# A change to a kernel

A Trainium2 kernel in Tile for eight cores. Each change is traced through the code before it is run; then its result is given, and at the end why.

## The inputs

From the reference program:

~~~python
kernel_name = 'mk_macaron_d2_jaxref_r8_f5cf4f'
~~~

The reference program's inputs, by name, type and shape, before any split over the cores:

~~~text
L0_attn_x: bfloat16 [16, 256, 128]
L0_attn_Wqa: bfloat16 [128, 64]
L0_attn_Wqb: bfloat16 [64, 128]
L0_attn_Wkva: bfloat16 [128, 32]
L0_attn_Wkvb: bfloat16 [32, 64]
L0_attn_Wout: bfloat16 [128, 128]
L0_attn_bout: bfloat16 [128]
L0_ffn_w_gate: bfloat16 [352, 128]
L0_ffn_w_up: bfloat16 [352, 128]
L0_ffn_w_down: bfloat16 [128, 352]
L1_attn_Wqkv: bfloat16 [128, 384]
L1_attn_bqkv: bfloat16 [384]
L1_attn_Wout: bfloat16 [128, 128]
L1_attn_bout: bfloat16 [128]
L1_ffn_router_w: bfloat16 [8, 128]
L1_ffn_w_gate: bfloat16 [8, 128, 512]
L1_ffn_w_up: bfloat16 [8, 128, 512]
L1_ffn_w_down: bfloat16 [8, 512, 128]
~~~

## The kernel

This version passes the check below.

~~~python
import numpy as np
from concourse import mybir
import concourse.bass as bass
F32 = mybir.dt.float32
F32R = mybir.dt.float32r
F16 = mybir.dt.float16
BF16 = mybir.dt.bfloat16
I16 = mybir.dt.int16
OP = mybir.AluOpType
ACT = mybir.ActivationFunctionType
AX = mybir.AxisListType
def input_shard_spec():
    return {"L0_attn_x": (("core_a", "core_b", "hbm"), None, None)}
def _host_consts():
    d = 8
    inv_freq = (1.0 / 10000.0 ** (np.arange(0, d, 2, dtype=np.float32) / d)).astype(np.float32)
    t = np.arange(256, dtype=np.float32)
    fr = np.outer(t, inv_freq).astype(np.float32)
    cos, sin = np.cos(fr), np.sin(fr)
    tab = np.zeros((128, 2, 16), np.float32)
    for tt in range(2):
        c, s = cos[tt * 128:(tt + 1) * 128], sin[tt * 128:(tt + 1) * 128]
        tab[:, tt, 0:8:2] = c
        tab[:, tt, 1:8:2] = c
        tab[:, tt, 8:16:2] = -s
        tab[:, tt, 9:16:2] = s
    return tab.reshape(128, 32)
def kernel(tc, ins, outs):
    nc = tc.nc
    import ml_dtypes
    V, S, G, T = nc.vector, nc.scalar, nc.gpsimd, nc.tensor
    ident_d = nc.inline_tensor(np.eye(128, dtype=np.float32).astype(ml_dtypes.bfloat16), name="ident_c")
    identf_d = nc.inline_tensor(np.eye(128, dtype=np.float32), name="identf_c")
    identh_d = nc.inline_tensor(np.eye(128, dtype=np.float16), name="identh_c")
    rope_d = nc.inline_tensor(_host_consts(), name="rope_c")
    sel = np.zeros((8, 8, 128), np.float32)
    for e in range(8):
        sel[e, e, :] = 1.0
    sel_d = nc.inline_tensor(sel.reshape(8, 1024).astype(ml_dtypes.bfloat16), name="sel_c")
    kk, qq = np.meshgrid(np.arange(128), np.arange(128), indexing="xy")
    NEG = -30000.0
    msk = np.zeros((128, 2, 128), np.float32)
    msk[:, 0, :] = np.where(kk > qq, NEG, 0.0)
    msk[:, 1, :] = np.where(kk < qq, NEG, 0.0)
    msk_d = nc.inline_tensor(msk.reshape(128, 256), name="mask_c")
    import contextlib
    st = contextlib.ExitStack()
    with st:
        cp = st.enter_context(tc.sbuf_pool(name="const", bufs=1))
        wk = st.enter_context(tc.sbuf_pool(name="work", bufs=1))
        ps = st.enter_context(tc.psum_pool(name="psum", bufs=2))
        def sb(shape, dt, name):
            return cp.tile(shape, dt, name=name)
        x_bf = sb([128, 4, 128], BF16, "x_bf")
        nc.sync.dma_start(out=x_bf[:], in_=ins["L0_attn_x"].rearrange("b (t p) e -> p (b t) e", p=128))
        wgu_n = sb([88, 8, 128], BF16, "wgu_n")
        nc.scalar.dma_start(out=wgu_n[:, 0:4, :], in_=ins["L0_ffn_w_gate"].rearrange("(c p) h -> p c h", p=88))
        nc.scalar.dma_start(out=wgu_n[:, 4:8, :], in_=ins["L0_ffn_w_up"].rearrange("(c p) h -> p c h", p=88))
        wd_n = sb([128, 352], BF16, "wd_n")
        nc.sync.dma_start(out=wd_n[:], in_=ins["L0_ffn_w_down"][:, :])
        ident = sb([128, 128], BF16, "ident")
        nc.sync.dma_start(out=ident[:], in_=ident_d[:, :])
        identh = sb([128, 128], F16, "identh")
        nc.sync.dma_start(out=identh[:], in_=identh_d[:, :])
        identf = sb([128, 128], F32, "identf")
        nc.sync.dma_start(out=identf[:], in_=identf_d[:, :])
        rope = sb([128, 2, 16], F32, "rope")
        nc.sync.dma_start(out=rope[:], in_=rope_d[:, :].rearrange("p (t c) -> p t c", t=2))
        wqa = sb([128, 64], BF16, "wqa")
        nc.sync.dma_start(out=wqa[:], in_=ins["L0_attn_Wqa"][:, :])
        wqb = sb([64, 128], BF16, "wqb")
        nc.sync.dma_start(out=wqb[:], in_=ins["L0_attn_Wqb"][:, :])
        wkva = sb([128, 32], BF16, "wkva")
        nc.sync.dma_start(out=wkva[:], in_=ins["L0_attn_Wkva"][:, :])
        wkvb = sb([32, 64], BF16, "wkvb")
        nc.sync.dma_start(out=wkvb[:], in_=ins["L0_attn_Wkvb"][:, :])
        wo0 = sb([128, 128], BF16, "wo0")
        nc.sync.dma_start(out=wo0[:], in_=ins["L0_attn_Wout"][:, :])
        bo0 = sb([1, 128], BF16, "bo0")
        nc.sync.dma_start(out=bo0[:], in_=ins["L0_attn_bout"][None, :])
        wqkv1 = sb([128, 384], BF16, "wqkv1")
        nc.sync.dma_start(out=wqkv1[:], in_=ins["L1_attn_Wqkv"][:, :])
        bq1 = sb([1, 384], BF16, "bq1")
        nc.sync.dma_start(out=bq1[:], in_=ins["L1_attn_bqkv"][None, :])
        wo1 = sb([128, 128], BF16, "wo1")
        nc.sync.dma_start(out=wo1[:], in_=ins["L1_attn_Wout"][:, :])
        bo1 = sb([1, 128], BF16, "bo1")
        nc.sync.dma_start(out=bo1[:], in_=ins["L1_attn_bout"][None, :])
        rw = sb([8, 128], BF16, "rw")
        nc.sync.dma_start(out=rw[:], in_=ins["L1_ffn_router_w"][:, :])
        selt = sb([8, 8, 128], BF16, "selt")
        nc.sync.dma_start(out=selt[:], in_=sel_d[:, :].rearrange("k (e m) -> k e m", e=8))
        maskt = sb([128, 2, 128], F32, "maskt")
        nc.sync.dma_start(out=maskt[:], in_=msk_d[:, :].rearrange("p (t c) -> p t c", t=2))
        mwg = sb([128, 8, 512], BF16, "mwg")
        mwu = sb([128, 8, 512], BF16, "mwu")
        mwd = sb([128, 8, 4, 128], BF16, "mwd")
        for h in range(2):
            es = slice(4 * h, 4 * h + 4)
            nc.sync.dma_start(out=mwg[:, es, :], in_=ins["L1_ffn_w_gate"][es].rearrange("e k f -> k e f"))
            nc.sync.dma_start(out=mwu[:, es, :], in_=ins["L1_ffn_w_up"][es].rearrange("e k f -> k e f"))
            nc.sync.dma_start(out=mwd[:, es], in_=ins["L1_ffn_w_down"][es].rearrange("e (c p) d -> p e c d", p=128))
        ones = sb([128, 512], BF16, "ones")
        V.memset(ones[:], 1.0)
        nhalf = sb([128, 4], F32, "nhalf")
        V.memset(nhalf[:], -0.5)
        zrow = sb([1, 512], BF16, "zrow")
        V.memset(zrow[:], 0.0)
        def bc(ap, n):
            return ap.unsqueeze(len(ap.shape)).to_broadcast(list(ap.shape) + [n])
        def quant(src, dst, P, nb, tag, floor=1e-12, bufs=1):
            amax = wk.tile([128, nb], F32, name="q_amax", tag=tag + "a", bufs=bufs)[:P]
            V.tensor_reduce(out=amax, in_=src, axis=AX.X, op=OP.max, apply_absolute_value=True)
            V.tensor_scalar(out=amax, in0=amax, scalar1=1.0 / 6.0, scalar2=floor, op0=OP.mult, op1=OP.max)
            inv = wk.tile([128, nb], F32, name="q_inv", tag=tag + "i", bufs=bufs)[:P]
            V.tensor_scalar(out=inv, in0=amax, scalar1=1.0 + 2.0 ** -16, scalar2=None, op0=OP.mult)
            V.reciprocal(out=inv, in_=inv)
            xn = wk.tile([128, nb, 16], F32, name="q_xn", tag={"wq1": "P0", "wq2": "P1"}.get(tag, tag + "x"), bufs=bufs)[:P]
            V.tensor_tensor(out=xn, in0=src, in1=bc(inv, 16), op=OP.mult)
            m = wk.tile([128, nb, 16], BF16, name="q_m", tag=tag + "m", bufs=bufs)[:P]
            V.tensor_scalar(out=m.bitcast(I16), in0=xn.bitcast(I16)[:, :, 1::2], scalar1=0x7F80, scalar2=None, op0=OP.bitwise_and)
            V.tensor_scalar(out=m, in0=m, scalar1=1.0, scalar2=96.0, op0=OP.max, op1=OP.mult)
            t = wk.tile([128, nb, 16], BF16, name="q_t", tag=tag + "t", bufs=bufs)[:P]
            V.tensor_tensor(out=t, in0=xn, in1=m, op=OP.add)
            V.tensor_tensor(out=t, in0=t, in1=m, op=OP.subtract)
            V.tensor_tensor(out=dst, in0=t, in1=bc(amax, 16), op=OP.mult)
        wgu_q = sb([88, 8, 128], F32, "wgu_q")
        quant(wgu_n[:].rearrange("p c (b k) -> p (c b) k", k=16), wgu_q[:].rearrange("p c (b k) -> p (c b) k", k=16), 88, 64, "wq1", bufs=1)
        wd_q = sb([128, 352], BF16, "wd_q")
        quant(wd_n[:].rearrange("p (b k) -> p b k", k=16), wd_q[:].rearrange("p (b k) -> p b k", k=16), 128, 22, "wq2", bufs=1)
        wguT = sb([128, 2, 352], F32R, "wguT")
        for c in range(8):
            pt = ps.tile([128, 88], F32, name="pt", tag="big", bufs=3)
            T.transpose(pt[:], wgu_q[:, c, :], identf[:88, :88])
            S.copy(out=wguT[:, c // 4, (c % 4) * 88:(c % 4) * 88 + 88], in_=pt[:])
        wdT = sb([128, 3, 128], BF16, "wdT")
        CH = [(0, 128), (128, 128), (256, 96)]
        for c, (o, n) in enumerate(CH):
            pt = ps.tile([128, 128], BF16, name="pt", tag="big", bufs=3)
            T.transpose(pt[:n, :], wd_q[:, o:o + n], ident[:])
            S.copy(out=wdT[:n, c, :], in_=pt[:n, :])
        w0 = sb([128, 192], F32R, "w0")
        pt = ps.tile([128, 128], BF16, name="pt", tag="big", bufs=3)
        T.transpose(pt[:64, :], wqa[:], ident[:])
        wqaT = sb([64, 128], BF16, "wqaT")
        S.copy(out=wqaT[:], in_=pt[:64, :])
        pt = ps.tile([128, 128], BF16, name="pt", tag="big", bufs=3)
        T.transpose(pt[:32, :], wkva[:], ident[:])
        wkvaT = sb([32, 128], BF16, "wkvaT")
        S.copy(out=wkvaT[:], in_=pt[:32, :])
        pw = ps.tile([128, 512], F32, name="pw", tag="acc")
        T.matmul(pw[:, 0:128], wqaT[:], wqb[:], start=True, stop=True)
        S.copy(out=w0[:, 0:128], in_=pw[:, 0:128])
        pw = ps.tile([128, 512], F32, name="pw", tag="acc")
        T.matmul(pw[:, 0:64], wkvaT[:], wkvb[:], start=True, stop=True)
        S.copy(out=w0[:, 128:192].rearrange("p (c f) -> p f c", c=2), in_=pw[:, 0:64].rearrange("p (f c) -> p f c", c=2))
        wqk1 = sb([128, 2, 4, 4, 32], BF16, "wqk1")
        G.memset(wqk1[:], 0.0)
        bqk1 = sb([1, 2, 4, 4, 32], BF16, "bqk1")
        G.memset(bqk1[:], 0.0)
        for c in range(2):
            G.tensor_copy(out=wqk1[:, c, :, :, 0:8], in_=wqkv1[:, c * 128:(c + 1) * 128].rearrange("p (i j d) -> p i j d", i=4, j=4))
            G.tensor_copy(out=bqk1[:, c, :, :, 0:8], in_=bq1[:, c * 128:(c + 1) * 128].rearrange("p (i j d) -> p i j d", i=4, j=4))
        pb = ps.tile([128, 512], F32, name="pb", tag="acc")
        for c in range(2):
            for i in range(4):
                T.matmul(pb[:, c * 4 + i:c * 4 + i + 1], bqk1[:, c, i].rearrange("p j d -> p (j d)"), ones[0:1, 0:1], start=True, stop=True)
        bcol = sb([128, 8], F32, "bcol")
        V.tensor_copy(out=bcol[:], in_=pb[:, 0:8])
        pbv = ps.tile([128, 512], F32, name="pbv", tag="acc")
        T.matmul(pbv[:, 0:128], bq1[:, 256:384], ones[0:1, 0:128], start=True, stop=True)
        bvb = sb([128, 128], BF16, "bvb")
        V.tensor_copy(out=bvb[:], in_=pbv[:, 0:128])
        bout = sb([128, 2, 128], F32, "bout")
        pbo = ps.tile([128, 512], F32, name="pbo", tag="acc")
        T.matmul(pbo[:, 0:128], ones[0:1, 0:128], bo0[:], start=True, stop=True)
        V.tensor_copy(out=bout[:, 0, :], in_=pbo[:, 0:128])
        pbo = ps.tile([128, 512], F32, name="pbo", tag="acc")
        T.matmul(pbo[:, 0:128], ones[0:1, 0:128], bo1[:], start=True, stop=False)
        T.matmul(pbo[:, 0:128], bvb[:], wo1[:], start=False, stop=True)
        V.tensor_copy(out=bout[:, 1, :], in_=pbo[:, 0:128])
        pt = ps.tile([128, 128], BF16, name="pt", tag="big", bufs=3)
        T.transpose(pt[:, 0:8], rw[:], ident[:8, :8])
        rwT = sb([128, 8], BF16, "rwT")
        S.copy(out=rwT[:], in_=pt[:, 0:8])
        qpad = [sb([128, 2, 5, 4, 32], F16, f"qpad{b}") for b in range(2)]
        vaug0 = [sb([128, 2, 4, 9], F16, f"vaug0{b}") for b in range(2)]
        vaug1 = [sb([128, 2, 16, 9], F16, f"vaug1{b}") for b in range(2)]
        for b in range(2):
            G.memset(qpad[b][:], 0.0)
            G.memset(vaug0[b][:], 1.0)
            G.memset(vaug1[b][:], 1.0)
        lall = sb([128, 4, 32], F32, "lall")
        def wt(shape, dt, name, b, bufs=1):
            return wk.tile(shape, dt, name=name, tag=f"{name}{b}", bufs=bufs)
        def big(shape, dt, name):
            return ps.tile(shape, dt, name=name, tag="big", bufs=3)
        def acc(shape, dt, name):
            return ps.tile(shape, dt, name=name, tag="acc", bufs=2)
        def lnorm(xin, b, dt):
            stt = wt([128, 2, 6], F32, "ln_st", b)
            mv = wt([128, 2, 2], F32, "ln_mv", b)
            for i in range(2):
                V.bn_stats(out=stt[:, i, :], in_=xin[:, i, :])
            for i in range(2):
                V.bn_aggr(out=mv[:, i, :], in_=stt[:, i, :])
            rs = wt([128, 2], F32, "ln_rs", b)
            V.tensor_scalar(out=rs[:], in0=mv[:, :, 1], scalar1=1e-5, scalar2=None, op0=OP.add)
            G.tensor_tensor(out=rs[:], in0=rs[:], in1=nhalf[:, 0:2], op=OP.pow)
            xn = wt([128, 2, 128], dt, "ln_xn" + ("f" if dt == F32 else "b"), b)
            for i in range(2):
                V.tensor_scalar(out=xn[:, i, :], in0=xin[:, i, :], scalar1=mv[:, i, 0:1], scalar2=rs[:, i:i + 1], op0=OP.subtract, op1=OP.mult)
            return xn
        def transp(src, b, f32):
            pt = big([128, 256], F32 if f32 else BF16, "ptx")
            for i in range(2):
                T.transpose(pt[:, i * 128:(i + 1) * 128], src[:, i, :], identf[:] if f32 else ident[:])
            o = wt([128, 256], F32R if f32 else BF16, "xT" + ("f" if f32 else "b"), b)
            S.copy(out=o[:], in_=pt[:])
            return o
        def ffn(b, xin, xout):
            xn = lnorm(xin, b, F32)
            yield
            xq = wt([128, 2, 128], F32, "xq", b)
            quant(xn[:].rearrange("p n (b k) -> p (n b) k", k=16), xq[:].rearrange("p n (b k) -> p (n b) k", k=16), 128, 16, f"qx{b}")
            yield
            xqT = transp(xq, b, True)
            h = wt([128, 2, 352], F32, "ffn_h", b)
            for i in range(2):
                gu = big([128, 2, 512], F32, "gu")
                for c in range(2):
                    T.matmul(gu[:, c, 0:352], xqT[:, i * 128:(i + 1) * 128], wguT[:, c, :], start=True, stop=True)
                th = wt([128, 352], F32, "ffn_t", b, 2)
                S.activation(out=th[:], in_=gu[:, 0, 0:352], func=ACT.Tanh, scale=0.5)
                V.scalar_tensor_tensor(out=h[:, i, :], in0=th[:], scalar=1.0, in1=gu[:, 0, 0:352], op0=OP.add, op1=OP.mult)
                V.tensor_tensor(out=h[:, i, :], in0=h[:, i, :], in1=gu[:, 1, 0:352], op=OP.mult)
                yield
            hq = wt([128, 2, 352], BF16, "ffn_hq", b)
            hqT = wt([128, 2, 3, 128], BF16, "ffn_hqT", b)
            for i in range(2):
                quant(h[:, i].rearrange("p (b k) -> p b k", k=16), hq[:, i].rearrange("p (b k) -> p b k", k=16), 128, 22, f"qh{b}{i}", floor=2e-12)
                pt = big([128, 512], BF16, "pth")
                for c, (o, n) in enumerate(CH):
                    T.transpose(pt[:n, c * 128:(c + 1) * 128], hq[:, i, o:o + n], ident[:])
                S.copy(out=hqT[:, i, 0:2, :], in_=pt[:, 0:256].rearrange("p (c t) -> p c t", c=2))
                S.copy(out=hqT[:96, i, 2, :], in_=pt[:96, 256:384])
                y = acc([128, 128], F32, "ffn_y")
                for c, (o, n) in enumerate(CH):
                    T.matmul(y[:], hqT[:n, i, c, :], wdT[:n, c, :], start=(c == 0), stop=(c == 2))
                V.scalar_tensor_tensor(out=xout[:, i, :], in0=y[:], scalar=0.25, in1=xin[:, i, :], op0=OP.mult, op1=OP.add)
                yield
        def row_max(scores_for):
            mT = wk.tile([128, 4, 256], BF16, name="mT", tag="mT")
            for qb in range(2):
                mpad = wk.tile([128, 4, 4, 32], BF16, name="mpad", tag="mpad")
                V.memset(mpad[:], 0.0)
                mx = wk.tile([128, 4, 4], F32, name="mx", tag="mx")
                for i in range(4):
                    for j in range(4):
                        srow = wk.tile([128, 256], F32, name="srow", tag="srow", bufs=2)
                        nk = scores_for(qb, i, j, srow)
                        V.reduce_max(out=mx[:, i, j:j + 1], in_=srow[:, 0:nk], axis=AX.X)
                V.tensor_scalar(out=mpad[:, :, :, 0], in0=mx[:], scalar1=-1.0, scalar2=None, op0=OP.mult)
                pt = big([128, 512], BF16, "ptm")
                for i in range(4):
                    T.transpose(pt[:, i * 128:(i + 1) * 128], mpad[:, i].rearrange("p j d -> p (j d)"), ident[:])
                S.copy(out=mT[:, :, qb * 128:(qb + 1) * 128], in_=pt[:].rearrange("p (i q) -> p i q", i=4))
            return mT
        def out_proj(av, xb, xout, wo, b, slot):
            l = lall[:, slot, :]
            V.tensor_copy(out=l.rearrange("p (t h) -> p t h", t=2), in_=av[:, :, :, 8])
            r = wt([128, 32], F32, "rl", b)
            V.reciprocal(out=r[:], in_=l)
            O = wt([128, 2, 128], F16, "O", b)
            V.tensor_tensor(out=O[:].rearrange("p t (h d) -> p t h d", d=8), in0=av[:, :, :, 0:8], in1=bc(r[:].rearrange("p (t h) -> p t h", t=2), 8), op=OP.mult)
            pt = big([128, 256], F16, "pto")
            for t in range(2):
                T.transpose(pt[:, t * 128:(t + 1) * 128], O[:, t, :], identh[:])
            OT = wt([128, 256], F16, "OT", b)
            S.copy(out=OT[:], in_=pt[:])
            y = acc([128, 2, 128], F32, "yo")
            for t in range(2):
                T.matmul(y[:, t, :], OT[:, t * 128:(t + 1) * 128], wo[:], start=True, stop=True)
            V.tensor_tensor(out=xout, in0=y[:], in1=xb[:], op=OP.add)
        def attn0(b, xin, xout, safe):
            xn = lnorm(xin, b, F32)
            yield
            xnT = transp(xn, b, True)
            xb = wt([128, 2, 128], F32, "xb", b)
            G.tensor_tensor(out=xb[:], in0=xin, in1=bout[:, 0:1, :].to_broadcast([128, 2, 128]), op=OP.add)
            pq = acc([128, 2, 256], F32, "pq")
            for t in range(2):
                T.matmul(pq[:, t, 0:192], xnT[:, t * 128:(t + 1) * 128], w0[:], start=True, stop=True)
            yield
            r1 = wt([128, 2, 20, 8], F32, "rope1", b)
            r2 = wt([128, 2, 20, 8], F32, "rope2", b)
            qk = pq[:, :, 0:160].rearrange("p t (h d) -> p t h d", d=8)
            V.tensor_tensor(out=r1[:], in0=qk, in1=rope[:, :, 0:8].unsqueeze(2).to_broadcast([128, 2, 20, 8]), op=OP.mult)
            V.tensor_tensor(out=r2[:, :, :, 0:8:2], in0=qk[:, :, :, 1:8:2], in1=rope[:, :, 8:16:2].unsqueeze(2).to_broadcast([128, 2, 20, 4]), op=OP.mult)
            V.tensor_tensor(out=r2[:, :, :, 1:8:2], in0=qk[:, :, :, 0:8:2], in1=rope[:, :, 9:16:2].unsqueeze(2).to_broadcast([128, 2, 20, 4]), op=OP.mult)
            S.copy(out=vaug0[b][:, :, :, 0:8], in_=pq[:, :, 160:192].rearrange("p t (j d) -> p t j d", d=8))
            V.tensor_tensor(out=qpad[b][:, :, 4, :, 0:8], in0=r1[:, :, 16:20, :], in1=r2[:, :, 16:20, :], op=OP.add)
            QT = wt([128, 5, 256], F16, "QT0", b)
            for t in range(2):
                V.tensor_tensor(out=qpad[b][:, t, 0:4, :, 0:8].rearrange("p i j d -> p j i d"),
                                in0=r1[:, t, 0:16, :].rearrange("p (j i) d -> p j i d", j=4),
                                in1=r2[:, t, 0:16, :].rearrange("p (j i) d -> p j i d", j=4), op=OP.add)
                pt = big([128, 640], F16, "ptq")
                for i in range(5):
                    T.transpose(pt[:, i * 128:(i + 1) * 128], qpad[b][:, t, i].rearrange("p j d -> p (j d)"), identh[:])
                S.copy(out=QT[:, :, t * 128:(t + 1) * 128], in_=pt[:].rearrange("p (i q) -> p i q", i=5))
                yield
            sc = 8 ** -0.5
            mT = None
            if safe:
                def scores_for(qb, i, j, srow):
                    pS = big([128, 512], F32, "pS")
                    nk = 128 * (qb + 1)
                    T.matmul(pS[:, 0:nk], QT[32 * j:32 * j + 8, i, qb * 128:(qb + 1) * 128], QT[32 * j:32 * j + 8, 4, 0:nk], start=True, stop=True)
                    if qb:
                        V.tensor_copy(out=srow[:, 0:128], in_=pS[:, 0:128])
                    V.tensor_tensor(out=srow[:, qb * 128:qb * 128 + 128], in0=pS[:, qb * 128:qb * 128 + 128], in1=maskt[:, 0, :], op=OP.add)
                    return nk
                mT = row_max(scores_for)
            Pall = wt([128, 4, 4, 4, 128], BF16, "P", b)
            blocks = ((0, 0), (0, 1), (1, 1))
            for bi, (kb, qb) in enumerate(blocks):
                P = Pall[:, bi]
                for jj in range(2):
                    pS = big([128, 2, 512], F32, "sc0")
                    for j2 in range(2):
                        j = jj * 2 + j2
                        T.matmul(pS[:, j2, :], QT[32 * j:32 * j + 8, 4, kb * 128:(kb + 1) * 128], QT[32 * j:32 * j + 8, 0:4, qb * 128:(qb + 1) * 128], start=True, stop=not safe)
                        if safe:
                            T.matmul(pS[:, j2, :], ones[32 * j:32 * j + 1, 0:128], mT[32 * j:32 * j + 1, :, qb * 128:(qb + 1) * 128], start=False, stop=True)
                    S.activation(out=P[:, jj * 2:jj * 2 + 2].rearrange("p j i q -> p j (i q)"), in_=pS[:], func=ACT.Exp, scale=sc)
                    if kb == qb:
                        pp = P[:, jj * 2:jj * 2 + 2].rearrange("p j i q -> p (j i) q")
                        G.affine_select(out=pp, in_=pp, pattern=[[0, 8], [1, 128]], compare_op=OP.is_ge, fill=0.0, base=0, channel_multiplier=-1)
                    yield
            av = acc([128, 2, 16, 16], F32, "av")
            for j in range(4):
                for i in range(4):
                    h = 4 * j + i
                    T.matmul(av[:, 0, h, 0:9], Pall[:, 0, j, i, :], vaug0[b][:, 0, j, :], start=True, stop=True)
                    T.matmul(av[:, 1, h, 0:9], Pall[:, 1, j, i, :], vaug0[b][:, 0, j, :], start=True, stop=False)
                    T.matmul(av[:, 1, h, 0:9], Pall[:, 2, j, i, :], vaug0[b][:, 1, j, :], start=False, stop=True)
                yield
            out_proj(av, xb, xout, wo0, b, b)
            yield
        def attn1(b, xin, xout, safe):
            xn = lnorm(xin, b, BF16)
            yield
            xnT = transp(xn, b, False)
            xb = wt([128, 2, 128], F32, "xb", b)
            G.tensor_tensor(out=xb[:], in0=xin, in1=bout[:, 1:2, :].to_broadcast([128, 2, 128]), op=OP.add)
            QK = wt([128, 2, 4, 256], F16, "QK1", b)
            for c in (1, 0):
                pq = big([128, 4, 256], F32, "pq1")
                for i in range(4):
                    T.matmul(pq[:, i, :], wqk1[:, c, i].rearrange("p j d -> p (j d)"), xnT[:], start=True, stop=False)
                    T.matmul(pq[:, i, :], bqk1[:, c, i].rearrange("p j d -> p (j d)"), ones[0:1, 0:256], start=False, stop=True)
                (S.copy if c else V.tensor_copy)(out=QK[:, c], in_=pq[:])
            pv = acc([128, 2, 128], F32, "pv1")
            for t in range(2):
                T.matmul(pv[:, t, :], xnT[:, t * 128:(t + 1) * 128], wqkv1[:, 256:384], start=True, stop=True)
            V.tensor_copy(out=vaug1[b][:, :, :, 0:8], in_=pv[:].rearrange("p t (h d) -> p t h d", d=8))
            yield
            sc = float(np.float32(1.0 / np.sqrt(128)))
            mT = None
            if safe:
                def scores_for(qb, i, j, srow):
                    pS = big([128, 512], F32, "pS")
                    T.matmul(pS[:, 0:256], QK[32 * j:32 * j + 8, 0, i, qb * 128:(qb + 1) * 128], QK[32 * j:32 * j + 8, 1, i, :], start=True, stop=True)
                    V.tensor_copy(out=srow[:, qb * 128:qb * 128 + 128], in_=pS[:, qb * 128:qb * 128 + 128])
                    o = 128 * (1 - qb)
                    V.tensor_tensor(out=srow[:, o:o + 128], in0=pS[:, o:o + 128], in1=maskt[:, qb, :], op=OP.add)
                    return 256
                mT = row_max(scores_for)
            Pall = wt([128, 2, 4, 4, 256], BF16, "P", b)
            for i0 in range(0, 4, 2):
                for kb in range(2):
                    for jj in range(2):
                        pS = big([128, 2, 2, 256], F32, "sc1")
                        for di in range(2):
                            i = i0 + di
                            for j2 in range(2):
                                j = jj * 2 + j2
                                T.matmul(pS[:, j2, di, :], QK[32 * j:32 * j + 8, 1, i, kb * 128:(kb + 1) * 128], QK[32 * j:32 * j + 8, 0, i, :], start=True, stop=not safe)
                                if safe:
                                    T.matmul(pS[:, j2, di, :], ones[32 * j:32 * j + 1, 0:128], mT[32 * j:32 * j + 1, i, :], start=False, stop=True)
                        S.activation(out=Pall[:, kb, i0:i0 + 2, jj * 2:jj * 2 + 2, :].rearrange("p i j q -> p j i q"), in_=pS[:], func=ACT.Exp, scale=sc)
                        yield
                    ob = 1 - kb
                    pp = Pall[:, kb, i0:i0 + 2, :, ob * 128:(ob + 1) * 128].rearrange("p i j q -> p (i j) q")
                    sgn = 1 if kb == 0 else -1
                    G.affine_select(out=pp, in_=pp, pattern=[[0, 8], [-sgn, 128]], compare_op=OP.is_ge, fill=0.0, base=0, channel_multiplier=sgn)
            av = acc([128, 2, 16, 16], F32, "av")
            for h in range(16):
                i, j = h // 4, h % 4
                for qb in range(2):
                    for kb in range(2):
                        T.matmul(av[:, qb, h, 0:9], Pall[:, kb, i, j, qb * 128:(qb + 1) * 128], vaug1[b][:, kb, h, :], start=(kb == 0), stop=(kb == 1))
                if h % 4 == 3:
                    yield
            out_proj(av, xb, xout, wo1, b, 2 + b)
            yield
        def moe(b, xin, xout):
            xn = lnorm(xin, b, BF16)
            yield
            xnT = transp(xn, b, False)
            lg = big([128, 2, 8], F32, "lg")
            for i in range(2):
                T.matmul(lg[:, i, :], xnT[:, i * 128:(i + 1) * 128], rwT[:], start=True, stop=True)
            l = wt([128, 2, 8], F32, "l", b)
            V.tensor_copy(out=l[:], in_=lg[:])
            top = wt([128, 2, 8], F32, "top", b)
            for i in range(2):
                V.max(out=top[:, i, :], in_=l[:, i, :])
            sm = wt([128, 2], F32, "sm", b)
            V.tensor_tensor(out=sm[:], in0=top[:, :, 0], in1=top[:, :, 1], op=OP.add)
            d = wt([128, 2, 8], F32, "d", b)
            V.scalar_tensor_tensor(out=d[:], in0=l[:], scalar=2.0, in1=bc(sm[:], 8), op0=OP.mult, op1=OP.subtract)
            th = wt([128, 2, 8], F32, "th", b)
            S.activation(out=th[:], in_=d[:], func=ACT.Tanh, scale=0.5)
            mk = wt([128, 2, 8], F32, "mk", b)
            V.tensor_tensor(out=mk[:], in0=l[:], in1=top[:, :, 1:2].to_broadcast([128, 2, 8]), op=OP.is_ge)
            cw = wt([128, 2, 8], BF16, "cw", b)
            V.scalar_tensor_tensor(out=cw[:], in0=th[:], scalar=1.0, in1=mk[:], op0=OP.add, op1=OP.mult)
            pc = big([128, 256], BF16, "pc")
            for i in range(2):
                T.transpose(pc[:8, i * 128:(i + 1) * 128], cw[:, i, :], ident[:])
            cwT = wt([8, 256], BF16, "cwT", b)
            V.tensor_copy(out=cwT[:], in_=pc[:8, :])
            yield
            y = acc([128, 256], F32, "moe_y")
            T.matmul(y[:], zrow[:, 0:128], zrow[:, 0:256], start=True, stop=False, skip_group_check=True)
            xs = wt([128, 8, 256], BF16, "xs", b)
            for e in range(8):
                if e % 4 == 0:
                    pcb = big([128, 4, 256], F32, "pcb")
                    for k in range(4):
                        T.matmul(pcb[:, k, :], selt[:, e + k, :], cwT[:], start=True, stop=True)
                    V.tensor_tensor(out=xs[:, e:e + 4, :], in0=pcb[:], in1=xnT[:].unsqueeze(1).to_broadcast([128, 4, 256]), op=OP.mult)
                for c2 in range(2):
                    gu = big([128, 2, 2, 256], F32, "gum")
                    for c in range(2):
                        cc = (c2 * 2 + c) * 128
                        T.matmul(gu[:, 0, c, :], mwg[:, e, cc:cc + 128], xnT[:], start=True, stop=True)
                    for c in range(2):
                        cc = (c2 * 2 + c) * 128
                        T.matmul(gu[:, 1, c, :], mwu[:, e, cc:cc + 128], xs[:, e, :], start=True, stop=True)
                    sl = wt([128, 2, 256], BF16, "sl", b, 3)
                    S.activation(out=sl[:], in_=gu[:, 0], func=ACT.Silu)
                    h = wt([128, 2, 256], BF16, "hm", b, 3)
                    V.tensor_tensor(out=h[:], in0=sl[:], in1=gu[:, 1], op=OP.mult)
                    for c in range(2):
                        for i in range(2):
                            T.matmul(y[:, i * 128:(i + 1) * 128], h[:, c, i * 128:(i + 1) * 128], mwd[:, e, c2 * 2 + c, :], start=False, stop=(e == 7 and c2 == 1 and c == 1), skip_group_check=True)
                    yield
            V.scalar_tensor_tensor(out=xout, in0=y[:].rearrange("p (n d) -> p n d", n=2), scalar=0.25, in1=xin, op0=OP.mult, op1=OP.add)
            yield
        def run(*gens):
            live = [(g if isinstance(g, tuple) else (g, 1)) for g in gens]
            while live:
                nxt = []
                for g, n in live:
                    ok = True
                    for _ in range(n):
                        try:
                            next(g)
                        except StopIteration:
                            ok = False
                            break
                    if ok:
                        nxt.append((g, n))
                live = nxt
        xr = [sb([128, 4, 128], F32, f"xr{i}") for i in range(5)]
        fin = sb([128, 4, 128], BF16, "fin")
        def sl_(t, b):
            return t[:, 2 * b:2 * b + 2, :]
        def seq(*gs):
            for g in gs:
                yield from g
        def trunk(safe):
            F1 = [ffn(b, sl_(x_bf, b), sl_(xr[0], b)) for b in range(2)]
            A0 = [attn0(b, sl_(xr[0], b), sl_(xr[1], b), safe) for b in range(2)]
            F2 = [ffn(b, sl_(xr[1], b), sl_(xr[2], b)) for b in range(2)]
            M1 = [moe(b, sl_(xr[2], b), sl_(xr[3], b)) for b in range(2)]
            A1 = [attn1(b, sl_(xr[3], b), sl_(xr[4], b), safe) for b in range(2)]
            M2 = [moe(b, sl_(xr[4], b), sl_(fin, b)) for b in range(2)]
            if safe:
                for b in range(2):
                    run(seq(F1[b], A0[b], F2[b], M1[b], A1[b], M2[b]))
                return
            run(F1[0])
            run((A0[0], 2), F1[1])
            run((A0[1], 2), F2[0])
            run((M1[0], 2), F2[1])
            run(M1[1])
            run(A1[0], A1[1])
            run(M2[0], M2[1])
        trunk(False)
        okt = sb([128, 128], F32, "okt")
        okl = sb([128, 1], F32, "okl")
        lf = lall[:].rearrange("p s c -> p (s c)")
        V.tensor_scalar(out=okt[:], in0=lf, scalar1=1e-25, scalar2=None, op0=OP.is_ge)
        V.scalar_tensor_tensor(out=okt[:], in0=lf, scalar=1e25, in1=okt[:], op0=OP.is_le, op1=OP.mult)
        V.tensor_reduce(out=okl[:], in_=okt[:], axis=AX.X, op=OP.min)
        pk = big([128, 512], F32, "pk")
        onesf = sb([128, 1], F32, "onesf")
        V.memset(onesf[:], 1.0)
        T.matmul(pk[0:1, 0:1], okl[:], onesf[:], start=True, stop=True)
        nok = sb([1, 1], mybir.dt.int32, "nok")
        V.tensor_copy(out=nok[:], in_=pk[0:1, 0:1])
        cnt = nc.values_load(nok[0:1, 0:1], min_val=0, max_val=128)
        with tc.If(cnt < 128):
            trunk(True)
        every = sb([128, 8, 512], BF16, "every")
        with tc.collective(replica_groups=[list(range(8))], shared_outs=[every[:]], sems=1) as cc:
            (recv,) = cc.sems
            cc.remote_dma_broadcast_einops(every[:], fin[:].rearrange("p n d -> p (n d)"), remote_sem=recv, repeat="R p f -> S p R f")
            cc.wait_inc(recv, 16, acquire=[every[:]])
        ov = outs[0].rearrange("(r b) (t p) e -> p r b t e", r=8, p=128)
        for r in range(8):
            eng = nc.sync if r % 2 else nc.scalar
            eng.dma_start(out=ov[:, r], in_=every[:, r, :].rearrange("p (b t e) -> p b t e", b=2, t=2))
~~~

## The check

Each version is built for the chip and then run in the instruction-level simulator with its race detector on. The run must end, and the outputs must be finite and agree with the reference within bounds. A version can fail by a data race, a semaphore race, a deadlock, NaN or inf, wrong values, a read of memory that it has not written, or a refusal by the build. The simulator fills memory that was never written with NaN and refuses most reads of bytes that still belong to an earlier tile. Tile gives a tile its slot at its first write; tiles of one tag take their slots in the order in which the code first writes them, while other ready work may be reordered; a deadlock over slots is found when the kernel is built.

## Change 1, to the kernel above

~~~diff
--- before.py
+++ after.py
@@ -88,8 +88,9 @@
         nc.sync.dma_start(out=bo1[:], in_=ins["L1_attn_bout"][None, :])
         rw = sb([8, 128], BF16, "rw")
         nc.sync.dma_start(out=rw[:], in_=ins["L1_ffn_router_w"][:, :])
-        selt = sb([8, 8, 128], BF16, "selt")
-        nc.sync.dma_start(out=selt[:], in_=sel_d[:, :].rearrange("k (e m) -> k e m", e=8))
+        selt = sb([128, 8, 128], BF16, "selt")
+        G.memset(selt[:], 0.0)
+        nc.sync.dma_start(out=selt[0:8], in_=sel_d[:, :].rearrange("k (e m) -> k e m", e=8))
         maskt = sb([128, 2, 128], F32, "maskt")
         nc.sync.dma_start(out=maskt[:], in_=msk_d[:, :].rearrange("p (t c) -> p t c", t=2))
         mwg = sb([128, 8, 512], BF16, "mwg")
@@ -104,7 +105,7 @@
         V.memset(ones[:], 1.0)
         nhalf = sb([128, 4], F32, "nhalf")
         V.memset(nhalf[:], -0.5)
-        zrow = sb([1, 512], BF16, "zrow")
+        zrow = sb([128, 256], BF16, "zrow")
         V.memset(zrow[:], 0.0)
         def bc(ap, n):
             return ap.unsqueeze(len(ap.shape)).to_broadcast(list(ap.shape) + [n])
@@ -156,17 +157,11 @@
         S.copy(out=w0[:, 128:192].rearrange("p (c f) -> p f c", c=2), in_=pw[:, 0:64].rearrange("p (f c) -> p f c", c=2))
         wqk1 = sb([128, 2, 4, 4, 32], BF16, "wqk1")
         G.memset(wqk1[:], 0.0)
-        bqk1 = sb([1, 2, 4, 4, 32], BF16, "bqk1")
+        bqk1 = sb([128, 2, 4, 4, 32], BF16, "bqk1")
         G.memset(bqk1[:], 0.0)
         for c in range(2):
             G.tensor_copy(out=wqk1[:, c, :, :, 0:8], in_=wqkv1[:, c * 128:(c + 1) * 128].rearrange("p (i j d) -> p i j d", i=4, j=4))
-            G.tensor_copy(out=bqk1[:, c, :, :, 0:8], in_=bq1[:, c * 128:(c + 1) * 128].rearrange("p (i j d) -> p i j d", i=4, j=4))
-        pb = ps.tile([128, 512], F32, name="pb", tag="acc")
-        for c in range(2):
-            for i in range(4):
-                T.matmul(pb[:, c * 4 + i:c * 4 + i + 1], bqk1[:, c, i].rearrange("p j d -> p (j d)"), ones[0:1, 0:1], start=True, stop=True)
-        bcol = sb([128, 8], F32, "bcol")
-        V.tensor_copy(out=bcol[:], in_=pb[:, 0:8])
+            G.tensor_copy(out=bqk1[0:1, c, :, :, 0:8], in_=bq1[:, c * 128:(c + 1) * 128].rearrange("p (i j d) -> p i j d", i=4, j=4))
         pbv = ps.tile([128, 512], F32, name="pbv", tag="acc")
         T.matmul(pbv[:, 0:128], bq1[:, 256:384], ones[0:1, 0:128], start=True, stop=True)
         bvb = sb([128, 128], BF16, "bvb")
@@ -190,7 +185,15 @@
             G.memset(qpad[b][:], 0.0)
             G.memset(vaug0[b][:], 1.0)
             G.memset(vaug1[b][:], 1.0)
+        cwTs = [sb([128, 256], BF16, f"cwT{b}") for b in range(2)]
+        for b in range(2):
+            G.memset(cwTs[b][:], 0.0)
         lall = sb([128, 4, 32], F32, "lall")
+        log = {}
+        def note(key, ins):
+            log.setdefault(key, []).append(ins)
+        def after(x, y):
+            tc.add_manual_dep(x.ins, y.ins.name, mybir.DependencyInfo(mybir.DependencyClass.NoSync, mybir.DependencyReason.DATA), reason="table order")
         def wt(shape, dt, name, b, bufs=1):
             return wk.tile(shape, dt, name=name, tag=f"{name}{b}", bufs=bufs)
         def big(shape, dt, name):
@@ -333,7 +336,7 @@
                         T.matmul(pS[:, j2, :], QT[32 * j:32 * j + 8, 4, kb * 128:(kb + 1) * 128], QT[32 * j:32 * j + 8, 0:4, qb * 128:(qb + 1) * 128], start=True, stop=not safe)
                         if safe:
                             T.matmul(pS[:, j2, :], ones[32 * j:32 * j + 1, 0:128], mT[32 * j:32 * j + 1, :, qb * 128:(qb + 1) * 128], start=False, stop=True)
-                    S.activation(out=P[:, jj * 2:jj * 2 + 2].rearrange("p j i q -> p j (i q)"), in_=pS[:], func=ACT.Exp, scale=sc)
+                    note(("a0", b, safe), S.activation(out=P[:, jj * 2:jj * 2 + 2].rearrange("p j i q -> p j (i q)"), in_=pS[:], func=ACT.Exp, scale=sc))
                     if kb == qb:
                         pp = P[:, jj * 2:jj * 2 + 2].rearrange("p j i q -> p (j i) q")
                         G.affine_select(out=pp, in_=pp, pattern=[[0, 8], [1, 128]], compare_op=OP.is_ge, fill=0.0, base=0, channel_multiplier=-1)
@@ -359,7 +362,7 @@
                 pq = big([128, 4, 256], F32, "pq1")
                 for i in range(4):
                     T.matmul(pq[:, i, :], wqk1[:, c, i].rearrange("p j d -> p (j d)"), xnT[:], start=True, stop=False)
-                    T.matmul(pq[:, i, :], bqk1[:, c, i].rearrange("p j d -> p (j d)"), ones[0:1, 0:256], start=False, stop=True)
+                    T.matmul(pq[:, i, :], bqk1[:, c, i].rearrange("p j d -> p (j d)"), ones[:, 0:256], start=False, stop=True)
                 (S.copy if c else V.tensor_copy)(out=QK[:, c], in_=pq[:])
             pv = acc([128, 2, 128], F32, "pv1")
             for t in range(2):
@@ -389,7 +392,7 @@
                                 T.matmul(pS[:, j2, di, :], QK[32 * j:32 * j + 8, 1, i, kb * 128:(kb + 1) * 128], QK[32 * j:32 * j + 8, 0, i, :], start=True, stop=not safe)
                                 if safe:
                                     T.matmul(pS[:, j2, di, :], ones[32 * j:32 * j + 1, 0:128], mT[32 * j:32 * j + 1, i, :], start=False, stop=True)
-                        S.activation(out=Pall[:, kb, i0:i0 + 2, jj * 2:jj * 2 + 2, :].rearrange("p i j q -> p j i q"), in_=pS[:], func=ACT.Exp, scale=sc)
+                        note(("a1", b, safe), S.activation(out=Pall[:, kb, i0:i0 + 2, jj * 2:jj * 2 + 2, :].rearrange("p i j q -> p j i q"), in_=pS[:], func=ACT.Exp, scale=sc))
                         yield
                     ob = 1 - kb
                     pp = Pall[:, kb, i0:i0 + 2, :, ob * 128:(ob + 1) * 128].rearrange("p i j q -> p (i j) q")
@@ -405,7 +408,7 @@
                     yield
             out_proj(av, xb, xout, wo1, b, 2 + b)
             yield
-        def moe(b, xin, xout):
+        def moe(b, xin, xout, key):
             xn = lnorm(xin, b, BF16)
             yield
             xnT = transp(xn, b, False)
@@ -430,11 +433,11 @@
             pc = big([128, 256], BF16, "pc")
             for i in range(2):
                 T.transpose(pc[:8, i * 128:(i + 1) * 128], cw[:, i, :], ident[:])
-            cwT = wt([8, 256], BF16, "cwT", b)
-            V.tensor_copy(out=cwT[:], in_=pc[:8, :])
+            cwT = cwTs[b]
+            V.tensor_copy(out=cwT[0:8, :], in_=pc[:8, :])
             yield
             y = acc([128, 256], F32, "moe_y")
-            T.matmul(y[:], zrow[:, 0:128], zrow[:, 0:256], start=True, stop=False, skip_group_check=True)
+            T.matmul(y[:], ident[:], zrow[:], start=True, stop=False, skip_group_check=True)
             xs = wt([128, 8, 256], BF16, "xs", b)
             for e in range(8):
                 if e % 4 == 0:
@@ -451,7 +454,7 @@
                         cc = (c2 * 2 + c) * 128
                         T.matmul(gu[:, 1, c, :], mwu[:, e, cc:cc + 128], xs[:, e, :], start=True, stop=True)
                     sl = wt([128, 2, 256], BF16, "sl", b, 3)
-                    S.activation(out=sl[:], in_=gu[:, 0], func=ACT.Silu)
+                    note((key, b), S.activation(out=sl[:], in_=gu[:, 0], func=ACT.Silu))
                     h = wt([128, 2, 256], BF16, "hm", b, 3)
                     V.tensor_tensor(out=h[:], in0=sl[:], in1=gu[:, 1], op=OP.mult)
                     for c in range(2):
@@ -486,9 +489,9 @@
             F1 = [ffn(b, sl_(x_bf, b), sl_(xr[0], b)) for b in range(2)]
             A0 = [attn0(b, sl_(xr[0], b), sl_(xr[1], b), safe) for b in range(2)]
             F2 = [ffn(b, sl_(xr[1], b), sl_(xr[2], b)) for b in range(2)]
-            M1 = [moe(b, sl_(xr[2], b), sl_(xr[3], b)) for b in range(2)]
+            M1 = [moe(b, sl_(xr[2], b), sl_(xr[3], b), ("m1", safe)) for b in range(2)]
             A1 = [attn1(b, sl_(xr[3], b), sl_(xr[4], b), safe) for b in range(2)]
-            M2 = [moe(b, sl_(xr[4], b), sl_(fin, b)) for b in range(2)]
+            M2 = [moe(b, sl_(xr[4], b), sl_(fin, b), ("m2", safe)) for b in range(2)]
             if safe:
                 for b in range(2):
                     run(seq(F1[b], A0[b], F2[b], M1[b], A1[b], M2[b]))
@@ -497,24 +500,32 @@
             run((A0[0], 2), F1[1])
             run((A0[1], 2), F2[0])
             run((M1[0], 2), F2[1])
-            run(M1[1])
-            run(A1[0], A1[1])
-            run(M2[0], M2[1])
+            run(A1[0], M1[1])
+            run((A1[1], 1), (M2[0], 2))
+            flag()
+            run(M2[1])
+            m1, m2 = ("m1", False), ("m2", False)
+            after(log[m1, 0][0], log["a0", 1, False][-1])
+            after(log[m1, 1][0], log["a1", 0, False][-1])
+            after(log["a1", 1, False][0], log[m1, 1][-1])
+            after(log[m2, 0][0], log["a1", 1, False][-1])
+        cntv = []
+        def flag():
+            okt = sb([128, 128], F32, "okt")
+            okl = sb([128, 1], F32, "okl")
+            lf = lall[:].rearrange("p s c -> p (s c)")
+            V.tensor_scalar(out=okt[:], in0=lf, scalar1=1e-25, scalar2=None, op0=OP.is_ge)
+            V.scalar_tensor_tensor(out=okt[:], in0=lf, scalar=1e25, in1=okt[:], op0=OP.is_le, op1=OP.mult)
+            V.tensor_reduce(out=okl[:], in_=okt[:], axis=AX.X, op=OP.min)
+            pk = big([128, 512], F32, "pk")
+            onesf = sb([128, 1], F32, "onesf")
+            V.memset(onesf[:], 1.0)
+            T.matmul(pk[0:1, 0:1], okl[:], onesf[:], start=True, stop=True)
+            nok = sb([1, 1], mybir.dt.int32, "nok")
+            V.tensor_copy(out=nok[:], in_=pk[0:1, 0:1])
+            cntv.append(nc.values_load(nok[0:1, 0:1], min_val=0, max_val=128))
         trunk(False)
-        okt = sb([128, 128], F32, "okt")
-        okl = sb([128, 1], F32, "okl")
-        lf = lall[:].rearrange("p s c -> p (s c)")
-        V.tensor_scalar(out=okt[:], in0=lf, scalar1=1e-25, scalar2=None, op0=OP.is_ge)
-        V.scalar_tensor_tensor(out=okt[:], in0=lf, scalar=1e25, in1=okt[:], op0=OP.is_le, op1=OP.mult)
-        V.tensor_reduce(out=okl[:], in_=okt[:], axis=AX.X, op=OP.min)
-        pk = big([128, 512], F32, "pk")
-        onesf = sb([128, 1], F32, "onesf")
-        V.memset(onesf[:], 1.0)
-        T.matmul(pk[0:1, 0:1], okl[:], onesf[:], start=True, stop=True)
-        nok = sb([1, 1], mybir.dt.int32, "nok")
-        V.tensor_copy(out=nok[:], in_=pk[0:1, 0:1])
-        cnt = nc.values_load(nok[0:1, 0:1], min_val=0, max_val=128)
-        with tc.If(cnt < 128):
+        with tc.If(cntv[0] < 128):
             trunk(True)
         every = sb([128, 8, 512], BF16, "every")
         with tc.collective(replica_groups=[list(range(8))], shared_outs=[every[:]], sems=1) as cc:
~~~

### Trace

1. Hunks in order.
- `selt` becomes [128, 8, 128] with `G.memset` and a DMA into rows 0:8.
- `zrow` becomes [128, 256].
- `bqk1` becomes 128 rows, with only row 0 filled by copies. The `pb`/`bcol` block goes (one "acc" tile fewer).
- `cwTs` (two constant tiles, zeroed) replace the work tile `cwT`. `log`, `note` and `after` are new.
- The Exp calls in `attn0` and `attn1` and the Silu in `moe` are recorded. The bias matmul in `attn1` takes `ones[:, 0:256]`.
- The opening matmul of `y` takes `ident[:]` and `zrow[:]`.
- `trunk` pairs `A1[0]` with `M1[1]` and `(A1[1], 1)` with `(M2[0], 2)`, calls `flag()` before `run(M2[1])`, and adds four manual edges. The check on `lall` moves into `flag`.

2. Widened operands: are all 128 rows written before they are read? `G.memset(selt[:], 0.0)` covers the tile and the DMA then writes rows 0:8; these overlap, so Tile orders them. `cwTs[b]` is zeroed whole and `V.tensor_copy(out=cwT[0:8, :], ...)` fills eight rows. The product over 128 rows therefore adds zeros only. `bqk1` is zeroed whole, row 0 gets the bias, and `ones` is [128, 512] of 1.0, so the bias row is unchanged. All values are finite, so no NaN times zero arises.

3. The `y` opener: `ident` is [128, 128] BF16 and `zrow` is [128, 256], giving [128, 256] of zeros with `start=True`. This sets the region exactly as before, one bank, one row of 1 KiB. It closes.

4. `bcol`: is it read anywhere after its removal? No printed line reads it. Removing one "acc" tile only shortens the rotation. Space: `selt` and `bqk1` cost the same bytes per partition as before, `zrow` halves, and `cwTs` replaces two tiles of 512 bytes. No growth of note.

5. `flag` and `cntv` are defined after `trunk` but before `trunk(False)` is called, so the names resolve. All four slots of `lall` have been traced when `flag()` runs: slots 0 and 1 by `A0`, slots 2 and 3 by `A1[0]` and `A1[1]`, both finished by their `run`. With `safe` true, `trunk` returns before `flag()`. This part holds.

6. The edges: `after(x, y)` calls `tc.add_manual_dep(x.ins, y.ins.name, ...)`, and the helper's name says x goes behind y. Which pairs run against the trace order? The first, `log[m1, 0][0]` behind `log["a0", 1, False][-1]`: `A0[1]` was traced in an earlier `run`, so x is later than y. That is consistent. The third, `log["a1", 1, False][0]` behind `log[m1, 1][-1]`, is also later behind earlier. The second, `log[m1, 1][0]` behind `log["a1", 0, False][-1]`, comes from one interleaved `run(A1[0], M1[1])`, so it needs the rounds.

7. Rounds of `run(A1[0], M1[1])`:
- Round 1: both do `lnorm`.
- Round 2: `A1[0]` traces `ptx`, two `pq1` and `pv1`; `M1[1]` traces `ptx`, `lg` and `pc`.
- Round 3: `A1[0]` traces `sc1` number 1 and Exp 1; `M1[1]` traces `moe_y`, `pcb`, `gum` 1 and Silu 1.
- Round 4: `sc1` 2 with Exp 2, then `gum` 2 with Silu 2.
- Round 5: `sc1` 3, then `gum` 3.
- Round 6: `sc1` 4, then `gum` 4.
- Round 10: `sc1` 8 with Exp 8, which is `log["a1", 0, False][-1]`.

So Silu 1, traced in round 3, is made to wait for Exp 8, traced in round 10. An edge that points forward is not itself a cycle. Is one closed by the pools?

8. Tag "big" has `bufs=3`, and its tiles are first written in code order: `sc1` 1, `pcb`, `gum` 1, `sc1` 2, `gum` 2, `sc1` 3, `gum` 3, `sc1` 4. `sc1` 1 to 3 are freed by Exp 1 to 3, and `pcb` by the multiply into `xs`. `gum` 1 is read by `S.activation(out=sl[:], in_=gu[:, 0], func=ACT.Silu)` and then by `V.tensor_tensor(out=h[:], in0=sl[:], in1=gu[:, 1], ...)`. Silu 1 waits on Exp 8, so `gum` 1 keeps its slot.

9. Could `gum` 2 and `gum` 3 be freed by their own Silus, which carry no edge? `sl` for b = 1 is one tag with three slots, first written in code order, so the `sl` tile of Silu 2 is not written before that of Silu 1. Silu 2 and Silu 3 thus stand behind Silu 1, and `gum` 2 and `gum` 3 stay held. After round 5 the three slots are `gum` 1, `gum` 2 and `gum` 3. `sc1` 4 has no slot, so Exp 4 and all later ones up to Exp 8 never come. The cycle is: Silu 1 waits for Exp 8, Exp 8 needs `sc1` 8, which stands behind `sc1` 4, which needs the slot of a `gum`, which waits for Silu 1.

10. Does the NoSync class weaken this? NoSync means no semaphore is emitted, but the edge is recorded to enforce an order, and both instructions are on one engine. ScalarE is a strict FIFO in the Trainium skill's TensorE page, so an order that puts Exp 8 in front of Silu 1 must be found, and none exists.

11. If the edge were read the other way, does the cycle vanish? Then `attn0`'s last Exp for b = 1 would wait for Silu 1 of `M1[0]`. That Silu needs `xr[2]`, hence `F2[0]`'s `ffn_y` tiles. Rounds of `run((A0[1], 2), F2[0])` give `A0[1]` two steps per `F2[0]` step. Its yields are one for `lnorm`, two for `QT`, six for Exps and four in `av`, so `av` is first written in its tenth step, in round 5. `F2[0]` yields after `lnorm`, after `quant`, and twice in the `gu` loop, so its first `ffn_y` is also traced in round 5, behind `av`. The "acc" order puts `ffn_y` behind `av`, whose first write reads `Pall[:, 0, ...]` only, so the `av` slot is taken early and held until `out_proj`. `out_proj` then needs a second "acc" tile `yo`, traced after the first `ffn_y` and before all uses end; whether this reading also closes is not needed, since the helper's name and its reason "table order" fix the direction.

12. Second place: `run((A1[1], 1), (M2[0], 2))` with `after(log[m2, 0][0], log["a1", 1, False][-1])`. Round 1 takes `M2[0]` through `lnorm` and the router. Round 2 traces `gum` 1 and `gum` 2 while `A1[1]` is at its projections. Round 3 traces `sc1` 1, then `gum` 3 and `gum` 4. Again three held `gum` tiles precede `sc1` 2, while the edge demands Exp 8. The same cycle exists.

13. Weighing: the data-side hunks hold. The second and fourth edges, set against three "big" slots filled in code order, leave no schedule at all. The forecast is a deadlock over slots found at the build, in `run(A1[0], M1[1])` first.

Verdict before the run: it deadlocks (chance of passing: 4 in 100).

### Result

The version deadlocked.

~~~text
concourse.bass_interp.DeadlockException: Deadlock detected!
Tile sc1_1387 (needed by I-1388, InstMatmult from kernel.py::392) is waiting for a slot of tag 'big' of pool 'psum' (bufs=3); all of that tag's slots are held by gum_1335, gum_1354, gum_1374.
If the tiles on a line above must be live at the same time, raise bufs= for their tag or give some of them another tag.
Core 0, ins I-1341, InstActivation from kernel.py::457 deadlocked waiting for instruction I-1470, InstActivation from kernel.py::395 to start in instruction I-1341
Core 0, ins I-1343, InstTensorTensor from kernel.py::459 deadlocked waiting for instruction I-1341, InstActivation from kernel.py::457 to complete in instruction I-1343
Core 0, ins I-1344, InstMatmult from kernel.py::462 deadlocked waiting for instruction I-1343, InstTensorTensor from kernel.py::459 to complete in instruction I-1344
Core 0, ins I-1345, InstMatmult from kernel.py::462 deadlocked waiting for instruction I-1343, InstTensorTensor from kernel.py::459 to complete in instruction I-1345
Core 0, ins I-1345, InstMatmult from kernel.py::462 deadlocked waiting for instruction I-1344, InstMatmult from kernel.py::462 to start in instruction I-1345
Core 0, ins I-1346, InstMatmult from kernel.py::462 deadlocked waiting for instruction I-1345, InstMatmult from kernel.py::462 to start in instruction I-1346
Core 0, ins I-1347, InstMatmult from kernel.py::462 deadlocked waiting for inst
~~~

## Trying a fix

Steps 7 to 9 found it: sc1_1387 is sc1 4, gum_1335, gum_1354 and gum_1374 are gum 1 to 3, I-1341 is Silu 1 and I-1470 is Exp 8. Step 12's pair repeats it. Both runs must trace Exp 8 before gum 1; the edges stay.

~~~diff
--- before.py
+++ after.py
@@ -501,6 +501,6 @@
             run((A0[1], 2), F2[0])
             run((M1[0], 2), F2[1])
-            run(A1[0], M1[1])
-            run((A1[1], 1), (M2[0], 2))
+            run((A1[0], 5), M1[1])
+            run((A1[1], 5), (M2[0], 2))
             flag()
             run(M2[1])
~~~

Exp 8 is step 10 of `attn1`, so five steps a round trace it in round 2. `M1[1]` reaches `gum` 1 in round 3, `M2[0]` in round 2 behind Exp 8. In "acc", `moe_y`, `av` and `yo` fit two slots because `av` is read out before `yo`. All four edges then point backward. The remaining risk is the early `values_load` in `flag`, which no earlier run reached. Chance of passing: 85 in 100.

The patched version passed the check.

The run confirms that raising both counts to 5, with all four edges kept, cures the fault at the build; it was not run on a chip. Neither count was tested alone. "Both runs must trace Exp 8 before gum 1" is too strong: `sc1` 8 ahead of `gum` 3 leaves a slot. The patch gives up interleaving `A1[0]`'s `av` steps with `M1[1]`'s experts; by the code a count of 4 would keep some, with Exp 8 still traced ahead of `gum` 1 in that run, but it was not run.

## Why change 1 failed

The deciding rule is that tiles of one tag are first written in code order, as stated with the check: a manual edge does not change that order, and these NoSync edges only add an order between two instructions. The original kernel had no such edges and ran `run(M1[1])` before `run(A1[0], A1[1])`. The build stops while the instructions are being ordered, so no program exists and nothing reaches a chip.

The trace in hindsight. Steps 7 to 9 decided it. Step 11 is false: "one for `lnorm`, two for `QT`, six for Exps and four in `av`" omits the yield after the `pq` matmuls and the last one. `av` is first written in the eleventh step, round 6, not "its tenth step, in round 5", so the first `ffn_y`, in round 5, is not "behind `av`" but ahead of it. The forecast did not rest on that. The message settles the edge's direction, which step 6 took from the helper's name. The second cycle, of step 12, was not run by itself; the patched version keeps its edge and traces the eight Exps of `A1[1]` before the `gum` tiles of `M2[0]`.

To carry over. When a manual edge makes one generator's instruction wait for a later one of another generator, list the first writes of the tag they share in code order, and check that the tiles the edge holds leave a slot for every tile needed to reach its target.
